# A change to a kernel

A Trainium2 kernel in raw Bass. Each change is traced through the code before it is run; then its result is given, and at the end why.

## The inputs

The reference program's inputs, by name, type and shape:

~~~text
x: float32 [8, 128, 256]
ctx_2048: float32 [8, 128, 256]
mask_Bx1x2048_fk1: float32 [8, 1, 256]
L0_attn_Wq: float32 [256, 2048]
L0_attn_Wk: float32 [256, 2048]
L0_attn_Wv: float32 [256, 4096]
L0_attn_Wo: float32 [4096, 256]
L0_attn_Wa: float32 [256, 16]
L0_attn_Wb: float32 [256, 16]
L0_attn_qcw: float32 [2048, 4]
L0_attn_qcb: float32 [2048]
L0_attn_kcw: float32 [2048, 4]
L0_attn_kcb: float32 [2048]
L0_attn_vcw: float32 [4096, 4]
L0_attn_vcb: float32 [4096]
L0_xattn_Wq: float32 [128, 128]
L0_xattn_bq: float32 [128]
L0_xattn_Wk: float32 [128, 128]
L0_xattn_bk: float32 [128]
L0_xattn_Wv: float32 [128, 128]
L0_xattn_bv: float32 [128]
L0_ffn_router_w: float32 [8, 256]
L0_ffn_shared_gate: float32 [176, 256]
L0_ffn_shared_up: float32 [176, 256]
L0_ffn_shared_down: float32 [256, 176]
L0_ffn_w_gate: float32 [8, 176, 256]
L0_ffn_w_up: float32 [8, 176, 256]
L0_ffn_w_down: float32 [8, 256, 176]
~~~

## The kernel

This version passes the check below. Parts that the changes do not touch are left out, as marked.

~~~python
from contextlib import ExitStack
import numpy as np
import concourse.bass as bass
from concourse import mybir
F32, F16, BF16 = mybir.dt.float32, mybir.dt.float16, mybir.dt.bfloat16
ACT = mybir.ActivationFunctionType
ALU = mybir.AluOpType
AX = mybir.AxisListType
P = 128
B, T, H = 8, 128, 256
CH = H // P
HK, DK, VE = 16, 128, 256
TAPS = 4
TILES = 2 + VE // P
G = 2
NB = B // G
TOK = NB * T
STEPS = HK * G
LOOPS = STEPS // 4 - 2
LEVELS = 7
# ... lines 21 to 66 left out
    def count(self, per, upto):
        return per * self.c + upto if self.i is None else self.i * (4 * per) + (per * self.c + upto)
# ... lines 69 to 74 left out
def need(eng, sem, value):
    if isinstance(value, int) and value <= 0:
        return
    eng.wait_ge(sem, value)
# ... lines 79 to 86 left out
def build(nc, d, out):
    with ExitStack() as whole:
        def sem(name):
            return whole.enter_context(nc.semaphore(name))
        def sb(name, shape, dt, ctx=whole):
            return ctx.enter_context(nc.sbuf_tensor(name, shape, dt))
        psum = whole.enter_context(nc.psum_tensor("psum", [P, 8, 512], F32))
        bank = [psum[:, n, :] for n in range(4)]
# ... lines 95 to 104 left out
        stackcol = sb("stackcol", [P, 4], F32)
        maskrow = sb("maskrow", [P, B, H], F32)
        maskcol = sb("maskcol", [P, B, 2], F32)
        wqs = sb("wqs", [P, 4, P], F32)
        wks = sb("wks", [P, 4, P], F32)
        wvt = sb("wvt", [P, P], F32)
        bvrow = sb("bvrow", [P, P], F32)
        bias5 = sb("bias5", [5, 2, 4, P], F16)
        mask5 = sb("mask5", [5, B, H], F16)
        kst = sb("kst", [P, B, 4, H], F16)
        vv = sb("vv", [P, B, 2, P], F32)
        loop = ExitStack()
        def lb(name, shape, dt):
            return sb(name, shape, dt, loop)
        xt = lb("xt", [P, CH, B * T], F32)
        xth = lb("xth", [P, CH, B * T], F16)
        xtl = lb("xtl", [P, CH, B * T], F16)
        wab = lb("wab", [P, CH, 2 * HK], F32)
        tri = lb("tri", [P, P], F32)
        levels = lb("levels", [P, LEVELS, P], F16)
# ... lines 125 to 140 left out
        whi = lb("whi", [P, 2, TILES, CH, P], F16)
        wlo = lb("wlo", [P, 2, TILES, CH, P], F16)
        wo = lb("wo", [P, 2, 2, H], F32)
        y = lb("y", [P, TILES, NB, T], F32)
        kq = lb("kq", [P, 2, NB, 2, T], F32)
        vt = lb("vt", [P, 2, 2, TOK], F32)
        sq = lb("sq", [P, NB, 2, T], F32)
        n2m = lb("n2m", [P, 2, NB], F32)
        lnn = lb("lnn", [P, 2, NB], F32)
# ... lines 150 to 153 left out
        decay = lb("decay", [P, NB, 2, T], F32)
        lm = lb("lm", [P, 4, NB, 2, T], F32)
        ct = lb("ct", [P, 4, LEVELS, NB, T], F16)
        ux = lb("ux", [P, 2, NB, 2, T], F16)
        t1b = lb("t1b", [P, NB, T], F16)
        t1c = lb("t1c", [P, NB, T], F16)
        x0h = lb("x0h", [P, NB, T], F16)
        x0f = lb("x0f", [P, NB, T], F32)
        r16 = lb("r16", [P, NB, T], F16)
# ... lines 163 to 172 stand in the diff
            return sb(name, shape, dt, late)
        wgb = fb("wgb", [P, CH, WT, P], BF16)
        wub = fb("wub", [P, CH, WT, P], BF16)
        wdb = fb("wdb", [P, WT, H], BF16)
        spread = fb("spread", [2 * NE, WT, P], F16)
        xm = fb("xm", [P, B, H], F32)
        qh = fb("qh", [P, 2, 2 * H], F16)
        qst = fb("qst", [P, 4, 2, H], F16)
        mx = fb("mx", [P, 2, 2, 4, 2], F32)
        mxs = fb("mxs", [P, 2, 2, 4, 2], F32)
        mrow = fb("mrow", [P, 2, 2, 2, 4, 32], F16)
# ... lines 184 to 208 left out
        combs = fb("combs", [P, B, 2, NE], F16)
        combt = fb("combt", [2 * NE, B * T], F16)
# ... lines 211 to 218 left out
        names = ("x_loaded", "consts_loaded", "xattn_loaded", "experts_loaded", "ffn_loaded", "stored")
        x_loaded, consts_loaded, xattn_loaded, experts_loaded, ffn_loaded, stored = [sem(n) for n in names]
        consts_cast, eps_set, tables_loaded = sem("consts_cast"), sem("eps_set"), sem("tables_loaded")
        stats_done, aggr_done, lnvar_done, rstd_done, xn_done = [sem(n) for n in ("stats_done", "aggr_done", "lnvar_done", "rstd_done", "xn_done")]
        xt_psum, xt_high, xt_low, xt_full = [sem(n) for n in ("xt_psum", "xt_high", "xt_low", "xt_full")]
        gate_psum, gate_step, gate_act, cum_psum, gates_done = [sem(n) for n in ("gate_psum", "gate_step", "gate_act", "cum_psum", "gates_done")]
        conv_scaled, conv_set = sem("conv_scaled"), sem("conv_set")
        w_loaded, w_split, w_high = sem("w_loaded"), sem("w_split"), sem("w_high")
        wo_loaded = [sem("wo_loaded0"), sem("wo_loaded1")]
        proj, biased, tapped, silu = [sem(n) for n in ("proj", "biased", "tapped", "silu")]
        squared, norm_psum, norm_sb, norm_ln, rc_done, part_step, rows_psum, rows_sb = [sem(n) for n in (
            "squared", "norm_psum", "norm_sb", "norm_ln", "rc_done", "part_step", "rows_psum", "rows_sb")]
        exponent, decayed, kq_psum, lm_done, masked = [sem(n) for n in ("exponent", "decayed", "kq_psum", "lm_done", "masked")]
        t1b_psum, t1b_sb, uxb_psum, uxb_sb = [sem(n) for n in ("t1b_psum", "t1b_sb", "uxb_psum", "uxb_sb")]
        t1c_psum, t1c_sb, uxc_psum, uxc_sb = [sem(n) for n in ("t1c_psum", "t1c_sb", "uxc_psum", "uxc_sb")]
        x0_full, res_psum, res_sb, y0_psum, y0_sb, y_psum, y_sb, out_psum, added = [sem(n) for n in (
# ... lines 235 to 242 stand in the diff
         e_psum, e_done, o_psum, den_ln, den_exp, den_masked, num_sb, o_scaled, late_set, v_wide) = [sem(n) for n in x_names]
        f_names = ("ft_psum", "ft_sb", "ftb_sb", "lg_psum", "lg_sb", "lg_max", "lg_exp", "route", "comb_split", "comb_psum", "comb_rows", "sh_psum",
                   "sh_sig", "sh_h", "gu_psum", "gate_sig", "gated", "cb_psum", "he_done", "down_done", "f_psum", "acc_step")
        (ft_psum, ft_sb, ftb_sb, lg_psum, lg_sb, lg_max, lg_exp, route, comb_split, comb_psum, comb_rows, sh_psum,
         sh_sig, sh_h, gu_psum, gate_sig, gated, cb_psum, he_done, down_done, f_psum, acc_step) = [sem(n) for n in f_names]
        ubank = [bank[0], bank[1]]
        ebank = [bank[2], bank[3]]
# ... lines 250 to 252 left out
        normp = ebank[1][:, 0:2 * NB]
# ... lines 254 to 269 left out
        def _(sp):
            for b in range(B):
                sp.dma_start(x1[:, b, :], x_in[:, b, :]).then_inc(x_loaded, 16)
            sp.dma_start(ident[:], d["ident"]).then_inc(consts_loaded, 16)
            sp.dma_start(tri[:], d["tri"]).then_inc(consts_loaded, 16)
            sp.dma_start(levels[:], d["levels"]).then_inc(consts_loaded, 16)
            sp.dma_start(wab[:, :, 0:HK], d["L0_attn_Wa"].rearrange("(c p) n -> p c n", p=P)).then_inc(consts_loaded, 16)
            sp.dma_start(wab[:, :, HK:], d["L0_attn_Wb"].rearrange("(c p) n -> p c n", p=P)).then_inc(consts_loaded, 16)
            sp.dma_start(cw[:], d["conv_w"]).then_inc(consts_loaded, 16)
            sp.dma_start(cb[:], d["conv_b"]).then_inc(consts_loaded, 16)
            def load_w(h):
                hs_ = bass.ds(h * DK, DK)
                sp.dma_start(wraw[:, 0], d["L0_attn_Wk"].rearrange("(c p) n -> p c n", p=P)[:, :, hs_]).then_inc(w_loaded, 16)
                sp.dma_start(wraw[:, 1], d["L0_attn_Wq"].rearrange("(c p) n -> p c n", p=P)[:, :, hs_]).then_inc(w_loaded, 16)
                for v in range(2):
                    sp.dma_start(wraw[:, 2 + v], d["L0_attn_Wv"].rearrange("(c p) n -> p c n", p=P)[:, :, bass.ds(h * VE + v * P, P)]).then_inc(w_loaded, 16)
            def load_wo(h, ring):
# ... lines 287 to 292 stand in the diff
                        load_wo(0, 0)
                    nxt = k.at(4)
                    if nxt.valid():
                        need(sp, w_split, nxt.head)
                        load_w(nxt.head)
                        if nxt.c // 2 >= 2:
# ... lines 299 to 308 stand in the diff
            for dst, name in ((sgt, "shared_gate_t"), (sut, "shared_up_t"), (rwt, "router_t")):
                sp.dma_start(dst[:], d[name].rearrange("(c p) n -> p c n", p=P)).then_inc(ffn_loaded, 16)
            sp.dma_start(sdt[:], d["shared_down_t"].rearrange("(c p) n -> p c n", p=NIH)).then_inc(ffn_loaded, 16)
            sp.dma_start(iota8[:], d["iota8"]).then_inc(ffn_loaded, 16)
            sp.dma_start(spread[:], d["spread"]).then_inc(ffn_loaded, 16)
            for b in range(B):
                sp.wait_ge(result, b // 2 + 1)
                sp.dma_start(out_v[:, b, :], x1[:, b, :]).then_inc(stored, 16)
            sp.wait_ge(stored, 16 * B)
        @block.gpsimd
        def _(pool):
# ... lines 320 to 327 left out
            pool.wait_ge(consts_loaded, 16 * 7)
            g.tensor_copy(ident16[:], ident[:]).then_inc(consts_cast, 1)
            g.tensor_copy(identb[:], ident[:]).then_inc(consts_cast, 1)
# ... lines 331 to 337 stand in the diff
                if user is not None:
                    pool.wait_ge(proj, user.count(4, 8))
                    pool.wait_ge(tapped, user.count(12, 24))
# ... lines 341 to 343 left out
                g.tensor_tensor(w, w, c64[:].to_broadcast([P, TILES * CH * P]), ALU.mult).then_inc(w_high, 1)
                pool.wait_ge(w_high, h * 2 + 1)
                g.tensor_tensor(wh, w, zero[:].to_broadcast([P, TILES * CH * P]), ALU.add).then_inc(w_high, 1)
                g.tensor_copy(cwh[:, ring, :, 0:TAPS], cw[:, h]).then_inc(conv_set, 1)
                g.tensor_copy(cwh[:, ring, :, TAPS], cb[:, h]).then_inc(conv_set, 1)
# ... lines 349 to 354 stand in the diff
                def cut(st, levels_):
                    if not st.valid():
                        return
                    pool.wait_ge(lm_done, st.count(2, 2))
                    need(pool, t1c_psum, st.at(-4).count(6, 6))
# ... lines 360 to 373 stand in the diff
                    g.tensor_tensor(parts[:, 0:12], rc[:], zero[:].to_broadcast([P, 12]), ALU.add).then_inc(part_step, 1)
                    pool.wait_ge(part_step, b0.count(4, 1))
                    g.tensor_tensor(rest[:], rc[:], parts[:, 0:12], ALU.subtract).then_inc(part_step, 1)
                    pool.wait_ge(part_step, b0.count(4, 2))
                    g.tensor_tensor(parts[:, 12:24], rest[:], zero[:].to_broadcast([P, 12]), ALU.add).then_inc(part_step, 1)
                    pool.wait_ge(part_step, b0.count(4, 3))
                    g.tensor_tensor(parts[:, 24:36], rest[:], parts[:, 12:24], ALU.subtract).then_inc(part_step, 1)
                if k.c % 2 == 0 and k.at(4).valid():
                    nxt = k.at(4)
# ... lines 383 to 390 stand in the diff
            pool.wait_ge(z_sb, STEPS * 2)
            pool.wait_ge(uxc_psum, STEPS * 6)
            pool.wait_ge(lm_done, STEPS * 2)
            pool.wait_ge(rows_psum, STEPS)
            pool.wait_ge(exponent, STEPS * 2)
            pool.wait_ge(squared, STEPS)
            pool.wait_ge(masked, STEPS * LEVELS)
# ... lines 398 to 403 stand in the diff
                g.dma_start(wdb[:], d["wd_t"].rearrange("(k p) h -> p k h", p=P)).then_inc(experts_loaded, 16)
            def mask_x(b):
                pool.wait_ge(xn_done, B + b + 1)
                g.tensor_tensor(xm[:, b], xn[:, b], maskrow[:, b], ALU.mult).then_inc(x_masked, 1)
            def widen(b):
                pool.wait_ge(v_ready, 2 * b + 2)
                need(pool, o_psum, 4 * (b - 1))
                for st in range(2):
                    g.tensor_copy(vz[:, b % 2, st].rearrange("p r (g c) -> p r g c", c=40)[:, :, :, 0:XD],
                                  vv[:, b, st].rearrange("p (r g c) -> p r g c", r=4, c=XD)).then_inc(v_wide, 1)
            def split_max(h):
# ... lines 415 to 418 left out
                g.tensor_scalar(ms, m, -1.0 / WSCALE, None, ALU.mult).then_inc(max_scaled, 1)
# ... lines 420 to 423 left out
            def weigh(b):
                pool.wait_ge(den_exp, b + 1)
                need(pool, o_scaled, b - 1)
                g.tensor_tensor(rmask[:, b % 2], rden[:, b % 2], maskrow[:, b], ALU.mult).then_inc(den_masked, 1)
# ... lines 428 to 430 left out
                g.tensor_tensor(oadd[:, b % 2], num[:, b % 2], rmask[:, b % 2], ALU.mult).then_inc(o_scaled, 1)
            def add_x(b):
                pool.wait_ge(o_scaled, b + 1)
                g.tensor_tensor(x1[:, b], x1[:, b], oadd[:, b % 2], ALU.add).then_inc(xdone, 1)
# ... lines 435 to 458 left out
            for b in range(B):
                pool.wait_ge(xn_done, 2 * B + b + 1)
                g.tensor_tensor(x1[:, b], x1[:, b], xn[:, b], ALU.add).then_inc(acc_step, 1)
# ... lines 462 to 469 left out
        def _(act):
            s = nc.scalar
            norm_act(act, 0, slice(0, B))
            for b in range(B):
                act.wait_ge(xt_psum, b + 1)
                s.activation(xt[:, :, b * T:(b + 1) * T], bank[b % 2][:, 0:H].rearrange("p (c t) -> p c t", c=CH), ACT.Copy).then_inc(xt_full, 1)
                act.wait_ge(xt_full, b + 1)
                s.activation(xth[:, :, b * T:(b + 1) * T], xt[:, :, b * T:(b + 1) * T], ACT.Copy).then_inc(xt_high, 1)
# ... lines 478 to 483 left out
            def t1_copy(psum_sem, sb_sem, dst, src, st, upto):
                act.wait_ge(psum_sem, st.count(6, upto))
                s.activation(dst, src, ACT.Copy).then_inc(sb_sem, 1)
            def slot(k):
# ... lines 488 to 491 left out
                def ccopy(level, hf):
                    if c.valid():
                        t1_copy(t1c_psum, t1c_sb, t1c[:, 2 * hf:2 * hf + 2], ctk[:, 0:256].rearrange("p (j t) -> p j t", j=2), c, 2 * (level - 4) + hf + 1)
                def zcopy(n):
                    if b.valid():
                        act.wait_ge(z_psum, b.count(2, n + 1))
                        need(act, out_psum, b.at(-2).count(2, 2))
                        s.activation(zz[:, b.c % 2, 2 * n:2 * n + 2], ubank[n].rearrange("p (j n) -> p j n", j=2), ACT.Copy).then_inc(z_sb, 1)
                def bias(n):
                    if a.valid():
                        act.wait_ge(proj, a.count(4, n + 1))
                        need(act, silu, a.count(2, 0 if n < 2 else 0))
                        if n == 0:
                            act.wait_ge(conv_set, a.head * 2 + 2)
                        s.activation(y[:, n], ubank[n % 2].rearrange("p (j t) -> p j t", j=NB), ACT.Identity,
                                     scale=cwh[:, (a.c // 2) % 2, n, TAPS - 1:TAPS],
                                     bias=cwh[:, (a.c // 2) % 2, n, TAPS:TAPS + 1]).then_inc(biased, 1)
                def exp(hf):
                    if b0.valid():
                        act.wait_ge(exponent, b0.count(2, hf + 1))
                        need(act, lm_done, b0.count(2, hf - 1))
                        s.activation(decay[:, 2 * hf:2 * hf + 2], ebank[hf].rearrange("p (j a t) -> p j a t", j=2, a=2), ACT.Exp).then_inc(decayed, 1)
                def x0copy(hf):
                    if c.valid():
# ... lines 516 to 518 left out
                        s.activation(x0f[:, js], x0h[:, js], ACT.Copy).then_inc(x0_full, 1)
                def y0copy(hf):
                    if c.valid():
                        act.wait_ge(y0_psum, c.count(2, hf + 1))
                        s.activation(y0s[:, 2 * hf:2 * hf + 2], ybank[hf][:, 0:256].rearrange("p (j t) -> p j t", j=2), ACT.Copy, scale=1.0 / 64).then_inc(y0_sb, 1)
                def ycopy(hf):
                    if c.valid():
                        act.wait_ge(y_psum, c.count(2, hf + 1))
                        s.activation(pt[:, 2 * hf:2 * hf + 2], ybank[hf][:, 0:256].rearrange("p (j t) -> p j t", j=2), ACT.Copy).then_inc(y_sb, 1)
# ... lines 528 to 531 left out
                def rowcopy():
                    if b0.valid():
                        act.wait_ge(rows_psum, b0.count(1, 1))
                        s.activation(rows[:], rowsp, ACT.Copy).then_inc(rows_sb, 1)
                def kq_silu():
# ... lines 537 to 541 left out
                    s.activation(kq[:, r].rearrange("p j a t -> p a j t"), y[:, 0:2], ACT.Silu).then_inc(silu, 1)
                    act.wait_ge(silu, a.count(2, 1))
                    need(act, norm_psum, a.count(1, 0))
                    s.activation(sq[:], kq[:, r], ACT.Square).then_inc(squared, 1)
                def v_silu():
                    if not a.valid():
                        return
                    act.wait_ge(tapped, a.count(12, 12))
# ... lines 550 to 561 stand in the diff
                        norm_act(act, 1, slice(0, NB))
                zcopy(0)
                ccopy(4, 0)
                bcopy(1, 0)
                logs()
                ccopy(4, 1)
                bias(0)
                first_norm()
                k_split(0)
                bcopy(1, 1)
                zcopy(1)
                ccopy(5, 0)
                bcopy(2, 0)
                rowcopy()
                bias(1)
                k_split(1)
                bcopy(2, 1)
                exp(0)
# ... lines 580 to 583 left out
                k_split(2)
                bcopy(3, 0)
                x0copy(0)
                ccopy(6, 1)
                x0copy(1)
                bcopy(3, 1)
                y0copy(0)
                ycopy(0)
                y0copy(1)
                bias(3)
                k_split(3)
                ycopy(1)
                kq_silu()
                v_silu()
            slots(act, slot)
            norm_act(act, 2, slice(NB, B))
            def q_split(h):
                act.wait_ge(q_psum, h + 1)
                need(act, q_stack, h - 1)
                s.activation(qh[:, h % 2], misc, ACT.Copy).then_inc(q_high, 1)
# ... lines 604 to 609 left out
            def inverse(b):
# ... lines 611 to 614 left out
                s.activation(num[:, b % 2], avb[:, 0:H], ACT.Copy).then_inc(num_sb, 1)
# ... lines 616 to 630 left out
            for b in range(B):
                act.wait_ge(ft_psum, b + 1)
                cols = slice(b * T, (b + 1) * T)
                s.activation(ft[:, :, cols], bank[b % 2][:, 0:H].rearrange("p (c t) -> p c t", c=CH), ACT.Copy).then_inc(ft_sb, 1)
                act.wait_ge(ft_sb, b + 1)
                s.activation(ftb[:, :, cols], ft[:, :, cols], ACT.Copy).then_inc(ftb_sb, 1)
# ... lines 637 to 643 left out
            s.activation(combt[:], bank[2].bitcast(F16)[0:2 * NE, :], ACT.Copy).then_inc(comb_rows, 1)
# ... lines 645 to 648 left out
        def moments(dve, n, bs):
            v = nc.vector
            done = (0, B, B, 2 * B)[n]
            for b in range(bs.start, bs.stop):
                if n == 0:
                    dve.wait_ge(x_loaded, 16 * B)
                elif n < 3:
                    dve.wait_ge(added, (STEPS - 2 + n) * 2)
# ... lines 657 to 662 left out
        def normalize(dve, n, bs):
            v = nc.vector
            dve.wait_ge(rstd_done, n + 1)
            for b in range(bs.start, bs.stop):
                v.tensor_scalar(xn[:, b], x1[:, b], mv[:, b, 0:1], rstd[:, b:b + 1], ALU.subtract, ALU.mult).then_inc(xn_done, 1)
        @block.vector
        def _(dve):
# ... lines 670 to 672 left out
            for b in range(B):
                cols = slice(b * T, (b + 1) * T)
                dve.wait_ge(xt_high, b + 1)
                v.tensor_tensor(xtl[:, :, cols], xt[:, :, cols], xth[:, :, cols], ALU.subtract).then_inc(xt_low, 1)
            dve.wait_ge(gate_psum, 1)
            v.tensor_copy(gz[:], bank[2][:, 0:B * 2 * HK]).then_inc(gate_step, 1)
# ... lines 679 to 681 left out
            dve.wait_ge(cum_psum, 1)
            v.tensor_copy(gcum[:].rearrange("p h b -> p b h"), bank[3][:, 0:B * HK].rearrange("p (b h) -> p b h", b=B)).then_inc(gates_done, 1)
            dve.wait_ge(gates_done, 1)
# ... lines 685 to 692 stand in the diff
                v.tensor_copy(biash, biasf).then_inc(bias_cast, 1)
                dve.wait_ge(mask_cast, 2)
                m5 = mask5[0:4].rearrange("p b n -> p (b n)")
                v.scalar_tensor_tensor(out=m5, in0=m5, scalar=stackcol[0:4, 3:4], in1=maskrow[0:4].rearrange("p b n -> p (b n)"), op0=ALU.mult, op1=ALU.add).then_inc(mask_ready, 1)
                dve.wait_ge(bias_cast, 1)
                v.tensor_copy(bias5[:], biash).then_inc(bias_cast, 1)
                dve.wait_ge(bias_cast, 2)
                v.scalar_tensor_tensor(out=bias5[0:4].rearrange("p k g n -> p (k g n)"), in0=biash[0:4].rearrange("p k g n -> p (k g n)"),
                                       scalar=stackcol[0:4, 2:3], in1=biasf[0:4].rearrange("p k g n -> p (k g n)"), op0=ALU.mult, op1=ALU.add).then_inc(bias_ready, 1)
            def slot(k):
# ... lines 703 to 733 left out
                def residual(hf):
                    if c.valid():
# ... lines 736 to 738 left out
                        v.scalar_tensor_tensor(out=r16[:, js], in0=ctk[:, 0:256].rearrange("p (j t) -> p j t", j=2), scalar=-64.0,
                                               in1=ident64[:].unsqueeze(1).to_broadcast([P, 2, P]), op0=ALU.mult, op1=ALU.add).then_inc(res_sb, 1)
                def taps(n):
                    if not a.valid():
                        return
                    u = ubank[n % 2].rearrange("p (j t) -> p j t", j=NB)
                    dve.wait_ge(biased, a.count(4, n + 1))
                    for sh in range(1, TAPS):
                        if sh > 1:
                            dve.wait_ge(tapped, a.count(12, 3 * n + sh - 1))
                        v.scalar_tensor_tensor(out=y[:, n, :, sh:], in0=u[:, :, 0:T - sh], scalar=cwh[:, (a.c // 2) % 2, n, TAPS - 1 - sh:TAPS - sh],
                                               in1=y[:, n, :, sh:], op0=ALU.mult, op1=ALU.add).then_inc(tapped, 1)
                def lmul(hf):
                    if b0.valid():
# ... lines 753 to 757 left out
                        v.tensor_tensor(lm[:, b0.c % 4, js].rearrange("p j a t -> p (j a t)"), ebank[hf], decay[:, js].rearrange("p j a t -> p (j a t)"), ALU.mult).then_inc(lm_done, 1)
                def add_out(hf):
                    if c.valid():
# ... lines 761 to 763 left out
                        v.tensor_tensor(x1[:, bs], x1[:, bs], ctk.rearrange("p (j n) -> p j n", j=2), ALU.add).then_inc(added, 1)
# ... lines 765 to 769 left out
                def terms():
                    if not b0.valid():
                        return
                    dve.wait_ge(norm_ln, b0.count(1, 1))
                    need(dve, part_step, b0.count(4, -2))
                    bs = slice(4 * b0.group, 4 * b0.group + 4)
# ... lines 776 to 793 stand in the diff
                level_b(1, 0)
# ... lines 795 to 802 stand in the diff
                level_b(1, 1)
                level_c(4, 1)
                level_b(2, 0)
                level_c(5, 0)
                taps(1)
                if k.i is None and k.c == STEPS:
                    normalize(dve, 1, slice(0, NB))
                kv_stack(1)
# ... lines 811 to 814 left out
                kv_stack(2)
# ... lines 816 to 818 left out
                residual(1)
                lmul(1)
                level_b(3, 0)
# ... lines 822 to 829 stand in the diff
                dve.wait_ge(row_psum, h + 1)
                q = qst[:, h % 4].rearrange("p g n -> p (g n)")
                v.tensor_tensor(q, q, misc.bitcast(F16)[:, 0:2 * H], ALU.add).then_inc(q_full, 1)
            def q_stack_(h):
                dve.wait_ge(q_high, h + 1)
                need(dve, e_psum, 4 * (h - 3))
                v.scalar_tensor_tensor(out=qst[:, h % 4].rearrange("p g n -> p (g n)"), in0=qh[:, h % 2], scalar=stackcol[:, 0:1], in1=misc,
                                       op0=ALU.mult, op1=ALU.add).then_inc(q_stack, 1)
            def maxima(n):
                h, g2, rp = n // 4, n // 2 % 2, n % 2
                dve.wait_ge(max_psum, n + 1)
                need(dve, max_scaled, h - 1)
                v.tensor_reduce(mx[:, h % 2, g2, 2 * rp:2 * rp + 2].rearrange("p r a -> p (r a)"),
                                pair_of("max", n).rearrange("p r (a s) -> p (r a) s", a=2), AX.X, ALU.max).then_inc(max_done, 1)
            q_stack_(0)
            normalize(dve, 2, slice(NB, B))
# ... lines 846 to 855 left out
            def shared_h(n):
                dve.wait_ge(sh_sig, n + 1)
                v.tensor_tensor(hs[:, n // 2, n % 2], psum[0:NIH, 6 + n % 2, :], sigf[:, n % 2], ALU.mult).then_inc(sh_h, 1)
            dve.wait_ge(lg_psum, 1)
            dve.wait_ge(ffn_loaded, 96)
            v.tensor_copy(logit[:].rearrange("p b e -> p (b e)"), bank[2][:, 0:B * NE]).then_inc(lg_sb, 1)
# ... lines 862 to 866 left out
            v.tensor_reduce(esum[:], expl[:], AX.X, ALU.add).then_inc(route, 1)
# ... lines 868 to 870 left out
            v.tensor_tensor(expl[:], expl[:], ersum[:].unsqueeze(2).to_broadcast([P, B, NE]), ALU.mult).then_inc(route, 1)
# ... lines 872 to 885 left out
            v.tensor_tensor(hot[:, 0], hot[:, 0], hot[:, 1], ALU.add).then_inc(route, 1)
            dve.wait_ge(route, 7 + 2 * B)
            v.scalar_tensor_tensor(out=comb[:], in0=expl[:], scalar=CSCALE, in1=hot[:, 0], op0=ALU.mult, op1=ALU.mult).then_inc(route, 1)
# ... lines 889 to 894 left out
            def gate(n):
                dve.wait_ge(gate_sig, n + 1)
                need(dve, he_done, n - 1)
                v.tensor_tensor(hu[:, n % 2], psum[:, 6 + n % 2, :], sig[:, n % 2], ALU.mult).then_inc(gated, 1)
            def weigh(n):
# ... lines 900 to 904 left out
                v.tensor_tensor(he[:, n % 3], psum[:, 2 + n % 2, :], hu[:, n % 2], ALU.mult).then_inc(he_done, 1)
            def add_ffn(gr):
                for jj in range(2):
                    bs = slice(gr * NB + 2 * jj, gr * NB + 2 * jj + 2)
                    dve.wait_ge(f_psum, 2 * gr + jj + 1)
                    dve.wait_ge(acc_step, gr * NB + 2 * jj + 2)
                    v.tensor_tensor(x1[:, bs], x1[:, bs], psum[:, jj, :].rearrange("p (j n) -> p j n", j=2), ALU.add).then_inc(result, 1)
# ... lines 912 to 920 left out
        def _(pe):
# ... lines 922 to 925 left out
            for b in range(B):
                pe.wait_ge(xn_done, b + 1)
                need(pe, xt_full, b - 1)
                for c in range(CH):
                    mm = t.transpose(bank[b % 2][:, c * P:(c + 1) * P], xn[:, b, c * P:(c + 1) * P], ident[:])
                mm.then_inc(xt_psum, 1)
            for b in range(B):
                pe.wait_ge(xt_full, b + 1)
                for c in range(CH):
                    mm = t.matmul(bank[2][:, b * 2 * HK:(b + 1) * 2 * HK], xt[:, c, b * T:(b + 1) * T], wab[:, c, :], start=(c == 0), stop=(c == CH - 1))
            mm.then_inc(gate_psum, 1)
            pe.wait_ge(gate_step, 2)
            t.matmul(bank[3][:, 0:B * HK], tri[:], gl[:, :, 0:HK], start=True, stop=True).then_inc(cum_psum, 1)
            pe.wait_ge(xt_low, B)
            pe.wait_ge(gates_done, 2)
            def slot(k):
                a, b0, b, c = k.at(2), k.at(1), k, k.at(-1)
                def proj_(n):
# ... lines 944 to 949 left out
                    if n < 2:
                        if b.valid():
                            pe.wait_ge(z_sb, b.count(2, n + 1))
# ... lines 953 to 957 left out
                    for m, (w_, x_, ch) in enumerate(ops):
                        mm = t.matmul(ubank[n % 2], w_[:, hr, n, ch, :], x_[:, ch, cols], start=(m == 0), stop=(m == len(ops) - 1))
                    mm.then_inc(proj, 1)
                def z(n):
                    if not b.valid():
# ... lines 963 to 968 stand in the diff
                    for j in range(2):
                        for vc in range(2):
                            mm = t.matmul(ubank[n][:, j * H:(j + 1) * H], vt[:, r, vc, (2 * n + j) * T:(2 * n + j + 1) * T], wo[:, hr, vc, :], start=(vc == 0), stop=(vc == 1))
                    mm.then_inc(z_psum, 1)
                def norms():
# ... lines 974 to 976 left out
                    need(pe, lm_done, b0.count(2, 0))
                    for kind in range(2):
                        for j in range(NB):
                            mm = t.matmul(normp[:, kind * NB + j:kind * NB + j + 1], sq[:, j, kind, :], ones[:], start=True, stop=True)
# ... lines 981 to 986 left out
                def exponents(hf):
# ... lines 988 to 994 left out
                    for jj in range(2):
                        j = 2 * hf + jj
                        t.matmul(e[:, jj * 256:(jj + 1) * 256], rows[:], select[:, 8 + j, :].unsqueeze(1).to_broadcast([P, 2, P]), start=False, stop=False, skip_group_check=True)
                        for kind in range(2):
                            o = jj * 256 + kind * P
                            mm = t.matmul(e[:, o:o + P], select[:, kind * NB + j, :], rows[:], start=False, stop=True, skip_group_check=True)
# ... lines 1001 to 1010 left out
                def b_first(hf):
# ... lines 1012 to 1015 left out
                    for jj in range(2):
                        cj = ct[:, b.c % 4, 0, 2 * hf + jj]
# ... lines 1018 to 1020 left out
                def t1(st, level, hf, dst, psum_sem, sb_sem, n, x_sem, x_n, per):
                    pe.wait_ge(x_sem, x_n)
                    pe.wait_ge(masked, st.count(7, level + 1))
                    need(pe, sb_sem, st.count(6, n - 1))
                    for jj in range(2):
                        mm = t.matmul(dst[:, jj * P:(jj + 1) * P], ct[:, st.c % 4, level, 2 * hf + jj], ux[:, st.c % 2, 2 * hf + jj, 1], start=True, stop=True)
                    mm.then_inc(psum_sem, 1)
                def both(st, hf, dst, t1s, sb_sem, n, x_sem, x_n, psum_sem):
                    pe.wait_ge(sb_sem, st.count(6, n))
# ... lines 1030 to 1043 left out
                def c_t1(level, hf):
                    if c.valid():
# ... lines 1046 to 1050 left out
                        else:
                            t1(c, level, hf, ctk, t1c_psum, t1c_sb, n, uxc_sb, c.count(6, n - 2), 6)
# ... lines 1053 to 1101 left out
                def outp(hf):
# ... lines 1103 to 1105 left out
                    pe.wait_ge(z_sb, c.count(2, hf + 1))
                    if hf == 0:
                        pe.wait_ge(res_sb, c.count(2, 2))
                    else:
                        pe.wait_ge(added, c.count(2, 1))
                    for jj in range(2):
# ... lines 1112 to 1138 stand in the diff
                c_t1(4, 0)
# ... lines 1140 to 1151 stand in the diff
                c_t1(5, 0)
                b_t1(2, 0)
                proj_(1)
                kv(1)
                b_ux(2, 0)
                b_t1(2, 1)
                c_ux(5, 0)
                exponents(0)
                exponents(1)
                c_t1(5, 1)
                proj_(2)
                kv(2)
                b_ux(2, 1)
                c_ux(5, 1)
                c_t1(6, 0)
                grams(0)
                c_ux(6, 0)
                b_t1(3, 0)
                grams(1)
                c_t1(6, 1)
                proj_(3)
                kv(3)
                b_ux(3, 0)
                c_ux(6, 1)
                residual(0)
                b_t1(3, 1)
                y0(0)
                residual(1)
                y1(0)
                y0(1)
# ... lines 1182 to 1187 stand in the diff
            pe.wait_ge(lm_done, STEPS * 2)
            pe.wait_ge(tapped, STEPS * 12)
            pe.wait_ge(added, STEPS * 2)
            pe.wait_ge(y_sb, STEPS * 2)
            pe.wait_ge(uxb_sb, STEPS * 8)
            pe.wait_ge(v_ready, 2 * B)
            pe.wait_ge(k_stack, 2 * B)
            def pair_free(kind, n):
                user = freed(kind, n)
                if user is not None:
                    pe.wait_ge(max_done if user[0] == "max" else e_done, user[1] + 1)
            def q_proj(h, g2):
                b, hh = h // 2, h % 2
                if g2 == 0:
# ... lines 1202 to 1205 left out
                o = misc[:, g2 * H:(g2 + 1) * H]
                t.matmul(o, wqs[:, 2 * hh + g2], xm[:, b], start=True, stop=False)
                mm = t.matmul(o, bias5[0:4, 0, 2 * hh + g2], mask5[0:4, b], start=False, stop=True)
                if g2 == 1:
                    mm.then_inc(q_psum, 1)
            def top_scores(n):
                h, g2, rp = n // 4, n // 2 % 2, n % 2
                b, gq = h // 2, h % 2 * 2 + g2
                pe.wait_ge(q_stack, h + 1)
                pair_free("max", n)
                for tt in range(2):
                    for rr in range(2):
                        ps = slice(32 * (2 * rp + rr), 32 * (2 * rp + rr) + 32)
                        mm = t.matmul(pair_of("max", n)[:, rr, tt * H:(tt + 1) * H], qst[ps, h % 4, g2, tt * P:(tt + 1) * P], kst[ps, b, gq, :], start=True, stop=True)
                mm.then_inc(max_psum, 1)
            def turn_max(h):
# ... lines 1222 to 1224 left out
                for g2 in range(2):
                    for tt in range(2):
                        o = g2 * H + tt * P
                        mm = t.transpose(misc.bitcast(F16)[:, o:o + P], mrow[:, h % 2, tt, g2].rearrange("p r n -> p (r n)"), ident16[:])
                mm.then_inc(row_psum, 1)
            def energies(n):
                h, g2, rp = n // 4, n // 2 % 2, n % 2
                b, gq = h // 2, h % 2 * 2 + g2
                pe.wait_ge(q_full, h + 1)
                pair_free("exp", n)
                for st in range(2):
                    for rr in range(2):
                        ps = slice(32 * (2 * rp + rr), 32 * (2 * rp + rr) + 32)
                        mm = t.matmul(pair_of("exp", n)[:, rr, st * H:(st + 1) * H], kst[ps, b, gq, st * P:(st + 1) * P], qst[ps, h % 4, g2, :], start=True, stop=True)
                mm.then_inc(e_psum, 1)
            def values(gn, st):
                b, gq = gn // 4, gn % 4
                if st == 0:
# ... lines 1243 to 1276 left out
            for b in range(B):
                pe.wait_ge(xn_done, 2 * B + b + 1)
# ... lines 1279 to 1398 left out
~~~

## The check

Each version is built for the chip and then run in the instruction-level simulator with its race detector on. The run must end, and the outputs must be finite and agree with the reference within bounds. A version can fail by a data race, a semaphore race, a deadlock, NaN or inf, wrong values, a read of memory that it has not written, or a refusal by the build. The simulator fills memory that was never written with NaN and refuses most reads of bytes that still belong to an earlier tile. The race detector takes semaphore waits and drains, with what follows from them, as order. Queue order serves between TensorE's matmuls and transposes, except in the row-tile case below; on another engine it does not order a compute instruction's write after an earlier compute instruction's read, whatever the distance. It also counts as data races, when nothing orders them, two engines on one PSUM bank and 32-partition quadrant, reads included; two matmuls from different row tiles of one tiling mode into one bank and quadrant; and two Pool instructions in which different Q7 cores both read or both write the same 16 partitions, the cores being counted from each operand's start partition. A wait on an engine's compute instruction covers its earlier compute instructions. Most reads of SBUF or PSUM bytes last written under another tensor's name are refused, padding included.

## Change 1, to the kernel above

~~~diff
--- before.py
+++ after.py
@@ -163,10 +163,11 @@
         y0s = lb("y0s", [P, NB, T], F16)
         pt = lb("pt", [P, NB, T], F32)
         zz = lb("zz", [P, 2, NB, H], F32)
-        ctxs = ct[:, 0:2].rearrange("p r l j t -> p (r l j t)")[:, 0:2 * B * H].bitcast(F32).rearrange("p (b n) -> p b n", b=B)
-        kh = y[:, 0].rearrange("p j t -> p (j t)").bitcast(F16).rearrange("p (h n) -> p h n", h=2)
-        biasf = y[0:5, 1:3].rearrange("p n j t -> p (n j t)").rearrange("p (k g n) -> p k g n", k=2, g=4)
-        biash = y[0:5, 3].rearrange("p j t -> p (j t)").bitcast(F16).rearrange("p (k g n) -> p k g n", k=2, g=4)
+        ctxs = xt[:].rearrange("p c n -> p (c n)").rearrange("p (b n) -> p b n", b=B)
+        kh = lb("kh", [P, 2, 2 * H], F16)
+        zrow = zz[0:5].rearrange("p r j n -> p (r j n)")
+        biasf = zrow[:, 0:8 * P].rearrange("p (k g n) -> p k g n", k=2, g=4)
+        biash = zrow[:, 8 * P:12 * P].bitcast(F16).rearrange("p (k g n) -> p k g n", k=2, g=4)
         loop.close()
         late = ExitStack()
         def fb(name, shape, dt):
@@ -235,8 +236,8 @@
             "x0_full", "res_psum", "res_sb", "y0_psum", "y0_sb", "y_psum", "y_sb", "out_psum", "added")]
         z_psum, z_sb = sem("z_psum"), sem("z_sb")
         xdone, result = sem("xdone"), sem("result")
-        kv_names = ("ctx_loaded", "bias_loaded", "ctx_masked", "mask_cast", "mask_ready", "bias_cast", "bias_ready", "k_psum", "k_high", "k_stack", "v_psum", "v_ready")
-        ctx_loaded, bias_loaded, ctx_masked, mask_cast, mask_ready, bias_cast, bias_ready, k_psum, k_high, k_stack, v_psum, v_ready = [sem(n) for n in kv_names]
+        kv_names = ("ctx_loaded", "ctx_masked", "mask_cast", "mask_ready", "bias_cast", "bias_ready", "k_psum", "k_high", "k_stack", "v_psum", "v_ready")
+        ctx_loaded, ctx_masked, mask_cast, mask_ready, bias_cast, bias_ready, k_psum, k_high, k_stack, v_psum, v_ready = [sem(n) for n in kv_names]
         x_names = ("x_masked", "q_psum", "q_high", "q_stack", "max_psum", "max_done", "max_scaled", "max_split", "row_psum", "q_full",
                    "e_psum", "e_done", "o_psum", "den_ln", "den_exp", "den_masked", "num_sb", "o_scaled", "late_set", "v_wide")
         (x_masked, q_psum, q_high, q_stack, max_psum, max_done, max_scaled, max_split, row_psum, q_full,
@@ -287,6 +288,10 @@
                 sp.dma_start(wo[:, ring], d["L0_attn_Wo"].rearrange("(v p) n -> p v n", p=P)[:, bass.ds(h * 2, 2), :]).then_inc(wo_loaded[ring], 16)
             def slot(k):
                 a = k.at(2)
+                if k.i is None and k.c == 1:
+                    sp.wait_ge(gate_psum, 1)
+                    sp.wait_ge(xt_low, B)
+                    sp.dma_start(ctxs, d["ctx_2048"].rearrange("b p s -> p b s")).then_inc(ctx_loaded, 16)
                 if k.c % 2 == 0:
                     if k.i is None and k.c == -2:
                         load_w(0)
@@ -299,10 +304,6 @@
                             sp.wait_ge(z_psum, nxt.at(-4).count(2, 4))
                         load_wo(nxt.head, (nxt.c // 2) % 2)
             slots(sp, slot)
-            sp.wait_ge(silu, STEPS * 2)
-            sp.dma_start(biasf, d["xbias"]).then_inc(bias_loaded, 16)
-            sp.wait_ge(t1c_psum, (STEPS - 2) * 6)
-            sp.dma_start(ctxs, d["ctx_2048"].rearrange("b p s -> p b s")).then_inc(ctx_loaded, 16)
             sp.wait_ge(added, STEPS * 2)
             sp.wait_ge(tapped, STEPS * 12)
             sp.wait_ge(xdone, B)
@@ -331,7 +332,7 @@
             g.tensor_scalar(ident64[:], ident[:], 64.0, None, ALU.mult).then_inc(consts_cast, 1)
             g.tensor_scalar(cw[:], cw[:], 1.0 / WSCALE, None, ALU.mult).then_inc(conv_scaled, 1)
             for dst, src in ((maskrow[:], d["mask_row"].partition_broadcast(P)),
-                             (wks[:], d["xk"]), (wvt[:], d["xv"]), (stackcol[:], d["stackcol"]),
+                             (wks[:], d["xk"]), (wvt[:], d["xv"]), (stackcol[:], d["stackcol"]), (biasf, d["xbias"]),
                              (bvrow[:], d["bv_row"].partition_broadcast(P)), (maskcol[:], d["mask_col"]), (wqs[:], d["xq"])):
                 g.dma_start(dst, src).then_inc(xattn_loaded, 16)
             def split(h, ring, user):
@@ -349,6 +350,7 @@
                 pool.wait_ge(w_high, h * 2 + 2)
                 g.tensor_tensor(wlo[:, ring].rearrange("p n c t -> p (n c t)"), w, wh, ALU.subtract).then_inc(w_split, 1)
             pool.wait_ge(conv_scaled, 3)
+            pool.wait_ge(xn_done, B)
             split(0, 0, None)
             def slot(k):
                 b, b0 = k, k.at(1)
@@ -360,14 +362,7 @@
                     for l in levels_:
                         g.tensor_tensor(ct[:, st.c % 4, l], lm[:, st.c % 4, :, 0, :],
                                         levels[:, l, :].unsqueeze(1).to_broadcast([P, NB, T]), ALU.mult).then_inc(masked, 1)
-                def mask_ctx(half):
-                    if k.i is None and k.c == STEPS - 1:
-                        pool.wait_ge(ctx_loaded, 16)
-                        pool.wait_ge(xattn_loaded, 16 * 7)
-                        for bb in range(4 * half, 4 * half + 4):
-                            g.tensor_tensor(ctxs[:, bb], ctxs[:, bb], maskrow[:, bb], ALU.mult).then_inc(ctx_masked, 1)
                 cut(b, range(2, 4))
-                mask_ctx(0)
                 if b0.valid():
                     pool.wait_ge(rc_done, b0.count(2, 2))
                     need(pool, rows_psum, b0.count(1, 0))
@@ -383,8 +378,12 @@
                     first = k.i is None and k.c <= -2
                     split(nxt.head, (nxt.c // 2) % 2, None if first else nxt.at(-4))
                 cut(b, range(4, LEVELS))
-                mask_ctx(1)
                 cut(b0, range(0, 2))
+                if k.i is None and k.c == STEPS - 3:
+                    pool.wait_ge(ctx_loaded, 16)
+                    pool.wait_ge(xattn_loaded, 16 * 8)
+                    for bb in range(B):
+                        g.tensor_tensor(ctxs[:, bb], ctxs[:, bb], maskrow[:, bb], ALU.mult).then_inc(ctx_masked, 1)
             slots(pool, slot)
             pool.wait_ge(added, STEPS * 2)
             pool.wait_ge(y_psum, STEPS * 2)
@@ -398,6 +397,7 @@
             pool.wait_ge(w_split, HK)
             pool.wait_ge(v_psum, B)
             pool.wait_ge(k_stack, 2 * B)
+            pool.wait_ge(bias_ready, 1)
             def load_experts():
                 g.dma_start(wgb[:].rearrange("p c k n -> p c (k n)"), d["wg_t"].rearrange("(c p) n -> p c n", p=P)).then_inc(experts_loaded, 16)
                 g.dma_start(wub[:].rearrange("p c k n -> p c (k n)"), d["wu_t"].rearrange("(c p) n -> p c n", p=P)).then_inc(experts_loaded, 16)
@@ -550,12 +550,12 @@
                     need(act, z_psum, a.at(-2).count(2, 2))
                     s.activation(vt[:, a.c % 2], y[:, 2:4].rearrange("p a j t -> p a (j t)"), ACT.Silu).then_inc(silu, 1)
                 def k_split(n):
-                    if k.i is None and k.c >= STEPS - 1:
-                        bb = (k.c - STEPS + 1) * 4 + n
-                        for hh in range(2):
-                            act.wait_ge(k_psum, 2 * bb + hh + 1)
-                            need(act, k_stack, 2 * bb + hh - 1)
-                            s.activation(kh[:, hh], bank[2 + hh], ACT.Copy).then_inc(k_high, 1)
+                    if k.i is None and k.c in (STEPS - 2, STEPS - 1):
+                        bb = (k.c - STEPS + 2) * 4 + n
+                        for m in range(2):
+                            act.wait_ge(k_psum, 2 * bb + m + 1)
+                            need(act, k_stack, 2 * bb + m - 1)
+                            s.activation(kh[:, 1 - m], ubank[1 - m], ACT.Copy).then_inc(k_high, 1)
                 def first_norm():
                     if k.i is None and k.c == STEPS:
                         s.preload_act_table_set("natural_log_exp_and_others")
@@ -685,8 +685,7 @@
             dve.wait_ge(gate_step, 2)
             v.tensor_tensor(gcol[:].rearrange("p h b -> p b h"), gl[:, :, HK:], gcum[:].rearrange("p h b -> p b h"), ALU.subtract).then_inc(gates_done, 1)
             def prepare_rows():
-                dve.wait_ge(xattn_loaded, 16 * 7)
-                dve.wait_ge(bias_loaded, 16)
+                dve.wait_ge(xattn_loaded, 16 * 8)
                 v.memset(mask5[:], 1.0).then_inc(mask_cast, 1)
                 dve.wait_ge(mask_cast, 1)
                 v.tensor_copy(mask5[0:4], maskrow[0:4]).then_inc(mask_cast, 1)
@@ -776,18 +775,22 @@
                     v.scalar_tensor_tensor(out=rc[:, 0:8].rearrange("p (a j) -> p a j", a=2), in0=lnn[:], scalar=-0.5,
                                            in1=gcum[:, b0.head, bs].unsqueeze(1).to_broadcast([P, 2, NB]), op0=ALU.mult, op1=ALU.add).then_inc(rc_done, 1)
                     v.scalar_tensor_tensor(out=rc[:, 8:12], in0=lnn[:, 0], scalar=-0.5, in1=gcol[:, b0.head, bs], op0=ALU.mult, op1=ALU.add).then_inc(rc_done, 1)
-                def kv_stack(n):
-                    if not (k.i is None and k.c >= STEPS - 1):
-                        return
-                    bb = (k.c - STEPS + 1) * 4 + n
-                    for hh in range(2):
-                        dve.wait_ge(k_high, 2 * bb + hh + 1)
-                        v.scalar_tensor_tensor(out=kst[:, bb, 2 * hh:2 * hh + 2].rearrange("p g n -> p (g n)"), in0=kh[:, hh], scalar=stackcol[:, 1:2],
-                                               in1=bank[2 + hh], op0=ALU.mult, op1=ALU.add).then_inc(k_stack, 1)
+                def v_add(bb):
                     dve.wait_ge(v_psum, bb + 1)
                     for st in range(2):
-                        v.scalar_tensor_tensor(out=vv[:, bb, st], in0=bvrow[:], scalar=maskcol[:, bb, st:st + 1], in1=bank[0][:, st * P:(st + 1) * P],
+                        v.scalar_tensor_tensor(out=vv[:, bb, st], in0=bvrow[:], scalar=maskcol[:, bb, st:st + 1], in1=ubank[0][:, st * P:(st + 1) * P],
                                                op0=ALU.mult, op1=ALU.add).then_inc(v_ready, 1)
+                def kv_stack(n):
+                    if not (k.i is None and k.c in (STEPS - 2, STEPS - 1)):
+                        return
+                    bb = (k.c - STEPS + 2) * 4 + n
+                    if n > 0:
+                        v_add(bb - 1)
+                    for m in range(2):
+                        hh = 1 - m
+                        dve.wait_ge(k_high, 2 * bb + m + 1)
+                        v.scalar_tensor_tensor(out=kst[:, bb, 2 * hh:2 * hh + 2].rearrange("p g n -> p (g n)"), in0=kh[:, hh], scalar=stackcol[:, 1:2],
+                                               in1=ubank[hh], op0=ALU.mult, op1=ALU.add).then_inc(k_stack, 1)
                 level_b(0, 0)
                 floor()
                 level_b(0, 1)
@@ -795,8 +798,6 @@
                 terms()
                 level_c(4, 0)
                 taps(0)
-                if k.i is None and k.c == STEPS - 2:
-                    prepare_rows()
                 if k.i is None and k.c == STEPS:
                     moments(dve, 1, slice(0, NB))
                 kv_stack(0)
@@ -822,8 +823,12 @@
                 add_out(0)
                 level_b(3, 1)
                 taps(3)
+                if k.i is None and k.c == -2:
+                    prepare_rows()
                 kv_stack(3)
                 add_out(1)
+                if k.i is None and k.c in (STEPS - 2, STEPS - 1):
+                    v_add((k.c - STEPS + 2) * 4 + 3)
             slots(dve, slot)
             moments(dve, 2, slice(NB, B))
             def q_full_(h):
@@ -963,6 +968,8 @@
                         return
                     r, hr = b.c % 2, (b.c // 2) % 2
                     pe.wait_ge(tapped, a.count(12, 3 * n - 3) if a.valid() else STEPS * 12)
+                    if k.i is None and k.c == STEPS - 1:
+                        pe.wait_ge(v_ready, NB * 2)
                     if n == 0:
                         pe.wait_ge(silu, b.count(2, 2))
                         pe.wait_ge(wo_loaded[hr], 16 * (b.c // 4 + 1) if b.i is None else b.i * 16 + 16 * (b.c // 4 + 1))
@@ -1112,27 +1119,32 @@
                         j = 2 * hf + jj
                         mm = t.matmul(ctk[:, jj * H:(jj + 1) * H], pt[:, j], zz[:, c.c % 2, j], start=True, stop=True)
                     mm.then_inc(out_psum, 1)
+                def v_proj(bb):
+                    pe.wait_ge(k_stack, 2 * bb + 2)
+                    for st in range(2):
+                        mm = t.matmul(ubank[0][:, st * P:(st + 1) * P], ctxs[:, bb, st * P:(st + 1) * P], wvt[:], start=True, stop=True)
+                    mm.then_inc(v_psum, 1)
                 def kv(n):
-                    if not (k.i is None and k.c >= STEPS - 1):
-                        return
-                    bb = (k.c - STEPS + 1) * 4 + n
-                    pe.wait_ge(ctx_masked, bb + 1)
+                    if not (k.i is None and k.c in (STEPS - 2, STEPS - 1)):
+                        return
+                    bb = (k.c - STEPS + 2) * 4 + n
                     if bb == 0:
                         pe.wait_ge(mask_ready, 1)
                         pe.wait_ge(bias_ready, 1)
-                        pe.wait_ge(lm_done, STEPS * 2)
-                        pe.wait_ge(z_sb, STEPS * 2 - 1)
-                    for hh in range(2):
-                        need(pe, k_stack, 2 * (bb - 1) + hh + 1)
+                    if n == 0:
+                        pe.wait_ge(z_sb, k.count(2, 2))
+                    else:
+                        v_proj(bb - 1)
+                    pe.wait_ge(ctx_masked, bb + 1)
+                    for m in range(2):
+                        hh = 1 - m
+                        if m == 1:
+                            need(pe, v_ready, 2 * bb)
                         for g2 in range(2):
-                            o = bank[2 + hh][:, g2 * H:(g2 + 1) * H]
+                            o = ubank[hh][:, g2 * H:(g2 + 1) * H]
                             t.matmul(o, wks[:, 2 * hh + g2], ctxs[:, bb], start=True, stop=False)
                             mm = t.matmul(o, bias5[:, 1, 2 * hh + g2], mask5[:, bb], start=False, stop=True)
                         mm.then_inc(k_psum, 1)
-                    need(pe, v_ready, 2 * bb)
-                    for st in range(2):
-                        mm = t.matmul(bank[0][:, st * P:(st + 1) * P], ctxs[:, bb, st * P:(st + 1) * P], wvt[:], start=True, stop=True)
-                    mm.then_inc(v_psum, 1)
                 b_first(0)
                 z(0)
                 norms()
@@ -1140,12 +1152,12 @@
                 b_first(1)
                 b_t1(1, 0)
                 proj_(0)
-                kv(0)
                 b_ux(1, 0)
                 b_t1(1, 1)
                 c_t1(4, 1)
                 c_ux(4, 0)
                 z(1)
+                kv(0)
                 c_ux(4, 1)
                 b_ux(1, 1)
                 turn()
@@ -1182,6 +1194,8 @@
                 outp(0)
                 y1(1)
                 b_ux(3, 1)
+                if k.i is None and k.c in (STEPS - 2, STEPS - 1):
+                    v_proj((k.c - STEPS + 2) * 4 + 3)
                 outp(1)
             slots(pe, slot)
             pe.wait_ge(z_sb, STEPS * 2)
~~~

### Trace

1. The hunks in order.
 - Views: `ctxs` moves from `ct` to all of `xt`; `kh` becomes its own [P,2,512] F16 tensor; `biasf` and `biash` move from `y` to `zz[0:5]`.
 - Semaphores: `bias_loaded` is dropped.
 - SP: the `ctxs` DMA moves into slot 1 behind `gate_psum` and `xt_low`; the tail loads and their waits on `silu` and `t1c_psum` go.
 - Pool setup: `biasf` joins the `xattn_loaded` list; a wait `xn_done >= B` is added.
 - Pool slots: the context masking becomes one block at the end of slot STEPS-3; after the loop a `bias_ready` wait is added.
 - ACT: `k_split` runs in slots STEPS-2 and STEPS-1, reading `ubank[1]` then `ubank[0]`.
 - DVE: `prepare_rows` waits `xattn_loaded` 128 and moves to the end of slot -2; `kv_stack` uses ubank, and `v_add` is split out.
 - PE: `z` gains a `v_ready` wait in slot STEPS-1; `v_proj` is split out; `kv` uses ubank; `kv(0)` moves from after `proj_(0)` to after `z(1)`; a last `v_proj` stands before `outp(1)`.

2. Shapes of the views. `xt` holds 2*1024 = 2048 F32 per partition, and `ctxs` needs 8*256 = 2048. `zrow` has 2*4*256 = 2048 F32; `biasf` takes 0:1024 (2*4*128) and `biash` takes 512 words, which are 1024 F16. All fit. `kh` adds 2 KiB to the loop space; the full sum cannot be formed from the printed lines.

3. Can the `ctxs` DMA overwrite `xt` while it is read? The PE reader is the gate matmul, closed by `sp.wait_ge(gate_psum, 1)`. The ACT copy to `xth` precedes the DVE subtract through `xt_high`, and that subtract is closed by `xt_low >= B`. The operands of the projection stand partly in omitted lines, so no further reader of `xt` is assumed. Masking waits `ctx_loaded` 16, and `kv` waits `ctx_masked`.

4. Does slot 1 exist outside the dynamic loop? The slot ranges are left out. The loop body uses `k.at(-1)` and waits as far back as `k.at(-3)`, which fits a static prologue that includes slot 1; nothing printed contradicts it.

5. Who may touch `zz` while it holds the bias? The DMA list now has 8 entries, which matches 16*8. `prepare_rows` sits on DVE at the end of slot -2. The first `zcopy` is in slot 0 and waits `z_psum`; `z(0)` there waits `tapped >= a.count(12, -3)`, which with a = 2 is 21. That value is reached by taps of slot -1, after `prepare_rows` on DVE, and a wait on an engine's compute instruction covers its earlier compute instructions. The order holds. The Pool queue issues the DMAs before its slots, so DVE's early wait can be met.

6. Removed waits. SP loses `silu` and `t1c_psum`; its later loads still wait `added`, `tapped` and `xdone >= B`. `bias_loaded` is replaced by the eighth `xattn_loaded`. PE's `kv` loses `lm_done STEPS*2`, which guarded banks 2 and 3; it now uses banks 0 and 1, so that guard is not the one needed.

7. Banks 0 and 1 in slots 30 and 31 (STEPS = 32). There `a` is 32 or 33, so `proj_`, `bias` and `taps` have no valid step. `z` still writes `ubank[0]` and `ubank[1]`, since `b` = 30 or 31 is valid. Are the kv matmuls kept off a bank that `zcopy` still reads? In slot 30 PE runs `z(0)`, `z(1)`, then `kv(0)`, which contains `pe.wait_ge(z_sb, k.count(2, 2))` = 2*30+2 = 62. `z_sb` gains one per `zcopy`: slots 0 to 29 give 60, slot 30 `zcopy(0)` gives 61 and `zcopy(1)` gives 62. The bank hazard is therefore closed, at the price of waiting for both copies.

8. Can ACT deliver 62? Its printed slot body reads `zcopy(0)`, `ccopy(4, 0)`, `bcopy(1, 0)`, `logs()`, `ccopy(4, 1)`, `bias(0)`, `first_norm()`, `k_split(0)`, `bcopy(1, 1)`, `zcopy(1)`. No hunk alters this order. In slot 30 `k_split(0)` is now live: bb = (30-32+2)*4+0 = 0, and it begins with `act.wait_ge(k_psum, 1)`. The only increment of `k_psum` is `mm.then_inc(k_psum, 1)` inside `kv`, and the first is in `kv(0)` of slot 30.

9. The cycle: ACT stands at `k_psum >= 1` and has not issued `zcopy(1)`, so `z_sb` stays at 61. PE stands in `kv(0)` at `z_sb >= 62`, before any k matmul, so `k_psum` stays at 0. The Trainium skill gives each engine its own instruction stream, and ScalarE's queue as strict FIFO, so `zcopy(1)` cannot pass the blocked wait.

10. Could another value escape it? The older code ran kv in slots 31 and 32, and asked at bb = 0 only for `STEPS * 2 - 1` = 63, which `zcopy(0)` of slot 31 meets before `k_split(0)`. The new wait needs the second copy as well. `z_sb` is raised nowhere else in the printed ACT order before `k_split(0)`. Slot 31 has the same shape: 64 needed, 63 available.

11. Remaining places. In slot 31 `z` waits `v_ready >= 8`, covered by four batches of two `v_add` increments ending in slot 30. `kh` is guarded by `k_stack >= 2*bb+m-1` against reuse two uses later, and `kv_stack` waits `k_high`. `v_proj(bb)` waits both stacks before overwriting `ubank[0]`, and the next kv on `ubank[0]` waits `v_ready` 2*bb. `pool.wait_ge(v_psum, B)` keeps the late loads off `xt`. These hold on paper.

12. Weighing: no race or unwritten read was found before slot 30, and the ACT–PE cycle there is independent of timing. The forecast is that PE and ACT block each other in slot 30 and the run never ends. The main doubt is the omitted lines; none of them lies between `bias(0)` and `zcopy(1)`.

Verdict before the run: it deadlocks (chance of passing: 3 in 100).

### Result

The version deadlocked.

~~~text
DeadlockException: Deadlock detected!
simulate(): machine quiescent with 10 timeline(s) still parked — deadlock:
  Core 0: ACT waits for PE, PE waits for ACT.
  The program has branches, so an instruction said to be still to come may never run.
  Core 0: ACT is stuck at I-1924 (Activation, kernel.py:558): k_psum (Sem174) is 0 and must be >= 1. PE I-7650 (Matmult, kernel.py:1146) would add 1, but comes 4 instructions after I-7646, where PE is stuck; 15 more instructions would add to it.
  Core 0: PE is stuck at I-7646 (EventSemaphore, just before kernel.py:1145): z_sb (Sem165) is 61 and must be >= 62. ACT I-1931 (Activation, kernel.py:499) would add 1, but comes 4 instructions after I-1924, where ACT is stuck; 2 more instructions would add to it.
  Core 0: SP is stuck at I-166 (EventSemaphore, just before kernel.py:311): added (Sem163) is 58 and must be >= 64. DVE I-3962 (TensorTensor, kernel.py:763) would add 1, but comes 39 instructions after I-3898, where DVE is stuck; 5 more instructions would add to it.
  Core 0: PL is stuck at I-646 (EventSemaphore, just before kernel.py:363): lm_done (Sem145) is 62 and must be >= 64. DVE I-3948 (TensorTensor, kernel.py:757) would add 1, but comes
~~~

## Trying a fix

Step 9 found it: `k_psum` 0 of 1 holds ACT, `z_sb` 61 of 62 holds PE. `kv(1)` hides a likely second cycle: `v_ready` 2 comes in `kv_stack(1)`, behind `level_b(2, 0)`, which likely needs the later `b_ux(2, 0)`. The V work therefore goes to the slot's end.

~~~diff
--- before.py
+++ after.py
@@ -568,7 +568,7 @@
                 bias(0)
                 first_norm()
-                k_split(0)
                 bcopy(1, 1)
                 zcopy(1)
+                k_split(0)
                 ccopy(5, 0)
                 bcopy(2, 0)
@@ -776,15 +776,16 @@
                                            in1=gcum[:, b0.head, bs].unsqueeze(1).to_broadcast([P, 2, NB]), op0=ALU.mult, op1=ALU.add).then_inc(rc_done, 1)
                     v.scalar_tensor_tensor(out=rc[:, 8:12], in0=lnn[:, 0], scalar=-0.5, in1=gcol[:, b0.head, bs], op0=ALU.mult, op1=ALU.add).then_inc(rc_done, 1)
-                def v_add(bb):
-                    dve.wait_ge(v_psum, bb + 1)
-                    for st in range(2):
-                        v.scalar_tensor_tensor(out=vv[:, bb, st], in0=bvrow[:], scalar=maskcol[:, bb, st:st + 1], in1=ubank[0][:, st * P:(st + 1) * P],
-                                               op0=ALU.mult, op1=ALU.add).then_inc(v_ready, 1)
+                def v_add(first):
+                    dve.wait_ge(v_psum, first + NB)
+                    for n in range(NB):
+                        bb = first + n
+                        for st in range(2):
+                            o = (n % 2) * H + st * P
+                            v.scalar_tensor_tensor(out=vv[:, bb, st], in0=bvrow[:], scalar=maskcol[:, bb, st:st + 1], in1=ubank[n // 2][:, o:o + P],
+                                                   op0=ALU.mult, op1=ALU.add).then_inc(v_ready, 1)
                 def kv_stack(n):
                     if not (k.i is None and k.c in (STEPS - 2, STEPS - 1)):
                         return
                     bb = (k.c - STEPS + 2) * 4 + n
-                    if n > 0:
-                        v_add(bb - 1)
                     for m in range(2):
                         hh = 1 - m
@@ -829,5 +830,5 @@
                 add_out(1)
                 if k.i is None and k.c in (STEPS - 2, STEPS - 1):
-                    v_add((k.c - STEPS + 2) * 4 + 3)
+                    v_add((k.c - STEPS + 2) * 4)
             slots(dve, slot)
             moments(dve, 2, slice(NB, B))
@@ -1120,9 +1121,11 @@
                         mm = t.matmul(ctk[:, jj * H:(jj + 1) * H], pt[:, j], zz[:, c.c % 2, j], start=True, stop=True)
                     mm.then_inc(out_psum, 1)
-                def v_proj(bb):
-                    pe.wait_ge(k_stack, 2 * bb + 2)
-                    for st in range(2):
-                        mm = t.matmul(ubank[0][:, st * P:(st + 1) * P], ctxs[:, bb, st * P:(st + 1) * P], wvt[:], start=True, stop=True)
-                    mm.then_inc(v_psum, 1)
+                def v_proj(first):
+                    pe.wait_ge(k_stack, 2 * (first + NB))
+                    for n in range(NB):
+                        for st in range(2):
+                            o = (n % 2) * H + st * P
+                            mm = t.matmul(ubank[n // 2][:, o:o + P], ctxs[:, first + n, st * P:(st + 1) * P], wvt[:], start=True, stop=True)
+                        mm.then_inc(v_psum, 1)
                 def kv(n):
                     if not (k.i is None and k.c in (STEPS - 2, STEPS - 1)):
@@ -1134,11 +1137,8 @@
                     if n == 0:
                         pe.wait_ge(z_sb, k.count(2, 2))
-                    else:
-                        v_proj(bb - 1)
                     pe.wait_ge(ctx_masked, bb + 1)
                     for m in range(2):
                         hh = 1 - m
-                        if m == 1:
-                            need(pe, v_ready, 2 * bb)
+                        need(pe, k_stack, 2 * bb + m - 1)
                         for g2 in range(2):
                             o = ubank[hh][:, g2 * H:(g2 + 1) * H]
@@ -1196,5 +1196,5 @@
                 b_ux(3, 1)
                 if k.i is None and k.c in (STEPS - 2, STEPS - 1):
-                    v_proj((k.c - STEPS + 2) * 4 + 3)
+                    v_proj((k.c - STEPS + 2) * 4)
                 outp(1)
             slots(pe, slot)
~~~

`zcopy(1)` now precedes `k_split(0)`, so `z_sb` reaches 62. Each `kv` waits only for the previous batch's `k_stack`. Four V products fill both ubanks after `k_stack` 8 or 16, and DVE reads them only after `v_psum` 4 or 8, so the engines never share a bank. Totals stay: `v_psum` 8, `v_ready` 16. The risk is left-out order around `kv_stack(2)` and other hazards of the change that the deadlock hid. Chance of passing: 77 in 100.

The patched version passed the check.

The run confirms that ACT and PE no longer block each other and that the check passes; the patched version was not run on a chip. Moving `k_split(0)` cures the fault shown. Regrouping V rests on a guess at left-out lines, and neither part was tested alone. It gives up interleaving V with K: a slot's first V product waits for the `k_stack` of all four batches. The forecast's "Each `kv` waits only for the previous batch's `k_stack`" is false: `ctx_masked` is also awaited.

## Why change 1 failed

The rule is that a wait inside a slot may ask only for work that its supplier issues ahead of anything waiting for what follows that wait. It comes from the code's issue order and from the skill page on PSUM: ScalarE's queue is strict FIFO. The passing kernel had the same ACT order, and was protected because its first kv asked only for the first copy of its slot. A chip would hang too; the Trainium skill on hangs names unsatisfiable semaphore waits as a cause (not run).

The trace in hindsight. Steps 7 to 9 decided it, and step 8 most, since it looked at what stands ahead of `zcopy(1)` on ACT.

Step 11 concluded too much: it checked the `v_ready` waits as guards of `ubank[0]`, and not whether DVE can reach `v_add(0)` while PE stands in `kv(1)`. That second cycle stays likely, because no run reached it with the change's V order in place: the patched version removed it together with the first. Steps 3 and 4 rested in part on left-out lines, namely the projection's operands and the slot ranges. Step 4 also says that the waits go as far back as `k.at(-3)`, which is one short: `cut(b, range(2, 4))` waits on `st.at(-4)` with `st` equal to `k`. That slot 30 was reached means that the early waits, among them those of `prepare_rows` in step 5, were met.

To carry over. When a wait for a later count is added on one engine, find the instruction that supplies that count and check that nothing before it on its engine waits, directly or through another engine, for work behind the new wait.
